# A change to a kernel

A Trainium2 kernel in Tile for eight cores. Each change is traced through the code before it is run; then its result is given, and at the end why.

## The inputs

From the reference program:

~~~python
kernel_name = 'mk_prb_d1_jaxref_r8_0ba156'
~~~

The reference program's inputs, by name, type and shape, before any split over the cores:

~~~text
L0_attn_X: bfloat16 [2, 1024, 256]
L0_attn_W_in: bfloat16 [256, 768]
L0_attn_b_in: bfloat16 [768]
L0_attn_W_out: bfloat16 [256, 256]
L0_attn_b_out: bfloat16 [256]
L0_attn_gamma: bfloat16 [256]
L0_attn_beta: bfloat16 [256]
L0_ffn_gate_w: bfloat16 [16, 256]
L0_ffn_w_gate: bfloat16 [16, 256, 176]
L0_ffn_w_up: bfloat16 [16, 256, 176]
L0_ffn_w_down: bfloat16 [16, 176, 256]
L0_ffn_sw_gate: bfloat16 [256, 352]
L0_ffn_sw_up: bfloat16 [256, 352]
L0_ffn_sw_down: bfloat16 [352, 256]
~~~

## The kernel

This version passes the check below.

~~~python
import numpy as np
import ml_dtypes
import concourse.bass as bass
from concourse import mybir
from concourse.libnrt import PhysicalAddress, physical_to_logical_core_id
from concourse.replica_groups import get_dma_mask_from_physical
BF = mybir.dt.bfloat16
F32 = mybir.dt.float32
ALU = mybir.AluOpType
ACTF = mybir.ActivationFunctionType
AX = mybir.AxisListType
ET = mybir.EngineType
EPS = 1e-5
S = 32
CH = ((0, 128), (128, 128), (256, 96))
def input_shard_spec():
    return {}
def _tables():
    c = np.zeros((128, 512), np.float32)
    p = np.arange(128)
    c[:, 0:512] = np.repeat(np.arange(32) - 32, 16)[None, :]
    hit = (p[:, None] % 64) == (p[None, :] // 2)
    d = np.zeros((8, 128, 520), np.float32)
    d[:, :, 264:392] = 0.5 * hit
    d[:, :, 392:520] = np.where(p[None, :] % 2 == 0, 1.0, -1.0) * hit
    inv = 1.0 / 10000.0 ** (np.arange(0, 128, 2) / 128.0)
    for r in range(8):
        th = 2.0 * (p * 8 + r)[:, None] * inv[None, :]
        d[r, :, 0:64] = 0.5 * np.cos(th)
        d[r, :, 64:128] = -0.5 * np.cos(th)
        d[r, :, 128:192] = -0.5 * np.sin(th)
        d[r, :, 192:256] = -0.5 * np.sin(th)
        d[r, :, 256:264] = np.arange(8)[None, :] < r
    bf = ml_dtypes.bfloat16
    return c.astype(bf), d.astype(bf)
def _rank(arm):
    return arm.logical % 8
def _phys(arm):
    first = int(arm) % 128 - int(arm) % 8
    return {physical_to_logical_core_id(q, arm.node_id_4) % 8: q for q in range(first, first + 8)}
def kernel(tc, ins, outs):
    nc = tc.nc
    V, G, A, T, SP = nc.vector, nc.gpsimd, nc.scalar, nc.tensor, nc.sync
    out = outs[0]
    ctab, dtab = _tables()
    ctab_d = nc.inline_tensor(ctab, name="ctab")
    dtab_d = nc.inline_tensor(dtab, name="dtab")
    with tc.sbuf_pool(name="sb", bufs=1) as sb, tc.psum_pool(name="ps", bufs=1) as ps:
        def st(shape, name, dt=BF):
            return sb.tile(shape, dt, name=name)
        def pt(name, shape, tag, bufs, dt=F32):
            return ps.tile(shape, dt, name=name, tag=tag, bufs=bufs)
        x = [st([128, 256], "x%d" % k) for k in range(2)]
        ident = st([128, 128], "ident")
        ct = st([128, 512], "ct")
        gw = st([16, 256], "gw")
        gbq = st([128, 6], "gbq")
        brow = st([128, 768], "brow")
        win = st([128, 2, 768], "win")
        dtt = st([128, 520], "dtt")
        swg = st([128, 2, 352], "swg")
        swu = st([128, 2, 352], "swu")
        wg = st([128, 2, 2, 176], "wg")
        wu = st([128, 2, 2, 176], "wu")
        wd = st([88, 2, 2, 256], "wd")
        swd = st([128, 3, 256], "swd")
        wout = st([128, 2, 256], "wout")
        xr = [st([128, 8, 2, S], "xr%d" % e) for e in range(2)]
        mall = st([128, 8, 32], "mall")
        aall = st([128, 8, 6], "aall", F32)
        yr = [st([128, 2, 256], "yr%d" % e) for e in range(2)]
        om = [st([128, 256], "om%d" % k) for k in range(2)]
        oall = [st([128, 8, 256], "oall%d" % k) for k in range(2)]
        ustr_t = st([128, 128], "ustr")
        ustr = ustr_t[:]
        iota = ct[:, 0:512].rearrange("p (s e) -> p s e", e=16)
        with tc.manual_schedule(engines={ET.PE, ET.DVE, ET.Activation, ET.Pool, ET.SP}):
            ones_t = st([128, 128], "ones")
            ones = ones_t[:]
            V.memset(ones, 1.0)
            V.memset(brow[:], 0.0)
            mhalf = st([128, 4], "mhalf", F32)
            V.memset(mhalf[:], -0.5)
            xv = ins["L0_attn_X"].rearrange("k (p r) d -> r k p d", r=8)
            A.preload_act_table(ACTF.Silu)
            G.affine_select(ident[:], ones, [[-1, 128]], ALU.is_equal, 0.0, base=0, channel_multiplier=1)
            G.affine_select(ustr, ones, [[1, 128]], ALU.is_gt, 0.0, base=0, channel_multiplier=-1)
            with nc.allow_non_contiguous_dma("tiny column vectors"):
                G.dma_start(out=gbq[:, 0:2], in_=ins["L0_attn_gamma"].rearrange("(t p) -> p t", p=128))
                G.dma_start(out=gbq[:, 2:4], in_=ins["L0_attn_beta"].rearrange("(t p) -> p t", p=128))
            for arm in tc.SwitchCoreId([ET.SP, ET.Activation], n=128):
                r = _rank(arm)
                SP.dma_start(out=x[0][:], in_=xv[r, 0])
                A.dma_start(out=gw[:], in_=ins["L0_ffn_gate_w"][:, :])
                SP.dma_start(out=x[1][:], in_=xv[r, 1])
                A.dma_start(out=ct[:], in_=ctab_d[:, :])
                SP.dma_start(out=win[:], in_=ins["L0_attn_W_in"].rearrange("(t p) n -> p t n", p=128))
                A.dma_start(out=brow[0:1, 0:512], in_=ins["L0_attn_b_in"][256:768].rearrange("(o n) -> o n", o=1))
                SP.dma_start(out=wg[:], in_=ins["L0_ffn_w_gate"][2 * r:2 * r + 2].rearrange("e (p t) i -> p e t i", t=2))
                SP.dma_start(out=wu[:], in_=ins["L0_ffn_w_up"][2 * r:2 * r + 2].rearrange("e (p t) i -> p e t i", t=2))
                SP.dma_start(out=dtt[:], in_=dtab_d[r, :, :])
                SP.dma_start(out=wd[:], in_=ins["L0_ffn_w_down"][2 * r:2 * r + 2].rearrange("e (m p) n -> p e m n", p=88))
        with tc.manual_schedule(engines={ET.PE, ET.DVE, ET.Activation, ET.Pool, ET.SP}), \
                tc.collective(replica_groups=[list(range(8))], sems=8,
                              shared_outs=[xr[0][:], xr[1][:], mall[:], aall[:], yr[0][:], yr[1][:], oall[0][:], oall[1][:]]) as cc:
            def fill(dst, n, width):
                for _ in range(n):
                    T.matmul(dst[:, 0:width], ones, ones.unsqueeze(1).broadcast_to([128, width // 128, 128]) if width > 128 else ones[:, 0:width],
                             start=True, stop=True)
            wt = pt("warm", [128, 512], "mm", 4)
            fill(wt, 4, 512)
            fill(wt, 1, 128)
            xT = [st([128, 2, 128], "xT%d" % k) for k in range(2)]
            gT = st([128, 2, 16], "gT")
            bst = st([128, 2, 6], "bst", F32)
            mv = st([128, 2, 2], "mv", F32)
            vv = st([128, 2, 2], "vv", F32)
            rr = st([128, 2, 2], "rr", F32)
            lgs = st([128, 2, 16], "lgs", F32)
            m8 = st([128, 2, 8], "m8", F32)
            mask = st([128, 2, 16], "mask")
            xn = [st([128, 256], "xn%d" % k) for k in range(2)]
            xnn = [st([128, 256], "xnn%d" % k) for k in range(2)]
            base = [st([128, 256], "base%d" % k, F32) for k in range(2)]
            th = st([128, 16], "th", F32)
            nb = st([128, 1], "nb", F32)
            ex = st([128, 16], "ex", F32)
            em = st([128, 16], "em", F32)
            E4 = st([128, 1], "E4", F32)
            Z = st([128, 1], "Z", F32)
            den = st([128, 1], "den", F32)
            w = st([128, 16], "w")
            mtmp = st([128, 8, 16], "mtmp")
            mixf = st([128, 2, 128], "mixf", F32)
            def xpose(k):
                tp = pt("xTp", [128, 2, 128], "tr", 2, BF)
                for t in range(2):
                    T.transpose(tp[:, t, :], x[k][:, t * 128:(t + 1) * 128], ident[:])
                A.copy(xT[k][:], tp[:])
            def mean_var(k):
                V.bn_aggr(mv[:, k, :], bst[:, k, :])
            def var_eps(k):
                V.tensor_scalar(vv[:, k, 0:1], mv[:, k, 1:2], EPS, None, ALU.add)
                V.tensor_scalar(vv[:, k, 1:2], mv[:, k, 1:2], 1.0 + EPS, EPS * EPS, ALU.mult, ALU.add)
            V.bn_stats(bst[:, 0, :], x[0][:])
            xpose(0)
            gps = pt("gps", [128, 2, 16], "tr", 2, BF)
            for t in range(2):
                T.transpose(gps[:, t, :], gw[:, t * 128:(t + 1) * 128], ident[0:16, 0:16])
            mean_var(0)
            V.tensor_scalar(gT[:], gps[:], -0.5, None, ALU.mult)
            var_eps(0)
            for i in range(2):
                G.tensor_tensor(rr[:, 0, i:i + 1], vv[:, 0, i:i + 1], mhalf[:, 0:1], ALU.pow)
            lg = [pt("lg0", [128, 512], "sm", 2), None]
            def logits_mm(k, dst):
                for t in range(2):
                    T.matmul(dst, xT[k][:, t, :], gT[:, t, :], start=(t == 0), stop=(t == 1))
            fill(lg[0], 1, 256)
            for t in range(2):
                T.matmul(lg[0][:, 16:32], ones, gT[:, t, :], start=(t == 0), stop=(t == 1))
            logits_mm(0, lg[0][:, 0:16])
            xpose(1)
            sgs = st([128, 16], "sgs", F32)
            V.bn_stats(bst[:, 1, :], x[1][:])
            V.tensor_copy(sgs[:], lg[0][:, 16:32])
            mean_var(1)
            V.scalar_tensor_tensor(lgs[:, 0], sgs[:], mv[:, 0, 0:1], lg[0][:, 0:16], ALU.mult, ALU.subtract)
            V.tensor_scalar(vv[:, 1, 0:1], mv[:, 1, 1:2], EPS, None, ALU.add)
            V.max(m8[:, 0, :], lgs[:, 0, :])
            V.tensor_scalar(vv[:, 1, 1:2], mv[:, 1, 1:2], 1.0 + EPS, EPS * EPS, ALU.mult, ALU.add)
            V.tensor_tensor(mask[:, 0], lgs[:, 0], m8[:, 0, 3:4].broadcast_to([128, 16]), ALU.is_ge)
            G.tensor_tensor(rr[:, 1, :], vv[:, 1, :], mhalf[:, 0:2], ALU.pow)
            rk = pt("rk", [128, 512], "sm", 2)
            fill(rk, 3, 256)
            T.matmul(rk[:, 0:16], ustr, mask[:, 0, :], start=True, stop=True)
            lg[1] = pt("lg1", [128, 16], "sm", 2)
            logits_mm(1, lg[1][:])
            V.tensor_scalar(xn[0][:], x[0][:], mv[:, 0, 0:1], rr[:, 0, 0:1], ALU.subtract, ALU.mult)
            lrm = st([128, 16], "lrm")
            V.scalar_tensor_tensor(lrm[:], mask[:, 0], -float(S), rk[:, 0:16], ALU.mult, ALU.add)
            V.scalar_tensor_tensor(lgs[:, 1], sgs[:], mv[:, 1, 0:1], lg[1][:], ALU.mult, ALU.subtract)
            oh = st([128, S, 16], "oh")
            V.tensor_tensor(oh[:], lrm[:].unsqueeze(1).broadcast_to([128, S, 16]), iota, ALU.is_equal)
            V.tensor_scalar(xnn[0][:], x[0][:], mv[:, 0, 0:1], rr[:, 0, 1:2], ALU.subtract, ALU.mult)
            G.tensor_tensor(base[0][:], x[0][:], xn[0][:], ALU.add)
            V.tensor_scalar(xnn[1][:], x[1][:], mv[:, 1, 0:1], rr[:, 1, 1:2], ALU.subtract, ALU.mult)
            gbf = st([128, 6], "gbf", F32)
            V.tensor_copy(gbf[:, 0:4], gbq[:, 0:4])
            V.scalar_tensor_tensor(nb[:], m8[:, 0, 0:1], -1.0, rr[:, 0, 0:1], ALU.mult, ALU.mult)
            xs = [st([128, 8, 2, S], "xs%d" % e) for e in range(2)]
            for e in range(2):
                gp = [pt("gp%d%d" % (e, t), [128, 8, S], "mm", 4) for t in range(2)]
                if e == 0:
                    fill(gp[0][:].rearrange("p r s -> p (r s)"), 4, 256)
                for t in range(2):
                    T.matmul(gp[t][:], xn[0][:, t::2], oh[:, :, e::2].rearrange("p s r -> p r s"), start=True, stop=True)
                A.copy(xs[e][:, :, 0, :], gp[0][:])
                V.tensor_copy(xs[e][:, :, 1, :], gp[1][:])
                if e == 0:
                    V.memset(swg[0:1, 0, 0:1], 0.0)
                    SP.dma_start(out=swg[:], in_=ins["L0_ffn_sw_gate"].rearrange("(t p) n -> p t n", p=128))
                    SP.dma_start(out=swu[:], in_=ins["L0_ffn_sw_up"].rearrange("(t p) n -> p t n", p=128))
                    SP.dma_start(out=wout[:], in_=ins["L0_attn_W_out"].rearrange("(t p) n -> p t n", p=128))
                    SP.dma_start(out=swd[:, 0:2], in_=ins["L0_ffn_sw_down"][0:256].rearrange("(m p) n -> p m n", p=128))
                    SP.dma_start(out=swd[0:96, 2], in_=ins["L0_ffn_sw_down"][256:352])
                    SP.dma_start(out=brow[0:1, 512:768], in_=ins["L0_attn_b_out"].rearrange("(o n) -> o n", o=1))
                inc = cc.remote_dma_broadcast_einops(
                    xr[e][:].rearrange("p r t s -> p (r t s)"), xs[e][:].rearrange("p r t s -> p (r t s)"),
                    remote_sem=cc.sems[e], rearrange="R p (S f) -> S p (R f)")
                cc.wait_inc(cc.sems[e], inc, acquire=[xr[e][:]])
            xnT = st([128, 2, 2, 128], "xnT")
            xaT = st([128, 2, 2, 128], "xaT")
            xap = []
            for k in range(2):
                tp = pt("xap%d" % k, [128, 2, 128], "tr", 2, BF)
                xap.append(tp)
                for t in range(2):
                    T.transpose(tp[:, t], xnn[k][:, t * 128:(t + 1) * 128], ident[:])
            for t in range(2):
                A.activation(xaT[:, t, 0], xap[0][:, t], ACTF.Identity, scale=gbf[:, t:t + 1], bias=gbf[:, 2 + t:3 + t])
                V.tensor_scalar(xaT[:, t, 1], xap[1][:, t], gbf[:, t:t + 1], gbf[:, 2 + t:3 + t], ALU.mult, ALU.add)
            V.max(m8[:, 1, :], lgs[:, 1, :])
            V.tensor_scalar(xn[1][:], x[1][:], mv[:, 1, 0:1], rr[:, 1, 0:1], ALU.subtract, ALU.mult)
            V.tensor_tensor(mask[:, 1], lgs[:, 1], m8[:, 1, 3:4].broadcast_to([128, 16]), ALU.is_ge)
            inc = cc.remote_dma_broadcast_einops(
                mall[:].rearrange("p r f -> p (r f)"), mask[:].rearrange("p k e -> p (k e)"),
                remote_sem=cc.sems[2], repeat="R p f -> S p (R f)")
            cc.wait_inc(cc.sems[2], inc, acquire=[mall[:]])
            A.activation(th[:], lgs[:, 0], ACTF.Tanh, scale=rr[:, 0, 0:1], bias=nb[:, 0:1])
            def xnT_k(k):
                tp = pt("xnp", [128, 2, 128], "tr", 2, BF)
                for t in range(2):
                    T.transpose(tp[:, t], xn[k][:, t * 128:(t + 1) * 128], ident[:])
                V.tensor_copy(xnT[:, :, k], tp[:])
            kv = [st([128, 2, 2, 128], "kv%d" % k) for k in range(2)]
            ss = st([128, 2, 2], "ss", F32)
            sqj = st([128, 2, 2, 128], "sqj")
            Dt = [st([128, 3, 128], "Dt%d" % k) for k in range(2)]
            Gt = [st([128, 2, 128], "Gt%d" % k) for k in range(2)]
            ssq = st([128, 2], "ssq", F32)
            sden = st([128, 2], "sden")
            def rotcols(ap):
                return ap.rearrange("p (v h f j) -> p v h j f", v=2, h=2, j=2)[:, :, 0]
            def passcols(ap):
                return ap.rearrange("p (v h d) -> p v h d", v=2, h=2)[:, :, 1]
            def keyval_mm(k):
                kp = pt("kp%d" % k, [128, 2, 2, 128], "mm", 4)
                for h, sel in ((0, passcols), (1, rotcols)):
                    T.matmul(kp[:, h], ones, sel(brow[:, 0:512]), start=True, stop=False)
                    for t in range(2):
                        T.matmul(kp[:, h], xaT[:, t, k], sel(win[:, t, 256:768]), start=False, stop=(t == 1))
                return kp
            def square(k, v, kp):
                if v == 0:
                    A.activation(sqj[:, 0], kp[:, :, v, :], ACTF.Square, accum_out=ss[:, k, v:v + 1])
                else:
                    V.scalar_tensor_tensor(sqj[:, 1], kv[k][:, :, v, :], 1.0, kv[k][:, :, v, :], ALU.mult, ALU.mult, accum_out=ss[:, k, v:v + 1])
            def prods(k, E):
                E.tensor_tensor(Dt[k][:, 0:2], kv[k][:, :, 0], kv[k][:, :, 1], ALU.mult)
                for j in range(2):
                    E.tensor_tensor(Dt[k][:, 2, j * 64:(j + 1) * 64], kv[k][:, 1, 0, j * 64:(j + 1) * 64],
                                    kv[k][:, 1, 1, (1 - j) * 64:(2 - j) * 64], ALU.mult)
                E.tensor_tensor(Gt[k][:], Dt[k][:, 1:3], dtt[:, 0:256].rearrange("p (a b) -> p a b", a=2), ALU.mult)
            def norms(k):
                V.tensor_tensor(ssq[:, k:k + 1], ss[:, k, 0:1], ss[:, k, 1:2], ALU.mult)
                G.tensor_tensor(sden[:, k:k + 1], ssq[:, k:k + 1], mhalf[:, 0:1], ALU.pow)
            mid = [st([88, 2, 256], "mid%d" % e) for e in range(2)]
            sge = [st([88, 2, 256], "sge%d" % e) for e in range(2)]
            ys = [st([128, 2, 256], "ys%d" % e) for e in range(2)]
            def expert_up(e):
                pg = pt("epg%d" % e, [88, 2, 256], "mm", 4)
                pu = pt("epu%d" % e, [88, 2, 256], "mm", 4)
                for dst, w_ in ((pg, wg), (pu, wu)):
                    for m in range(2):
                        for t in range(2):
                            T.matmul(dst[:, m], w_[:, e, t, m * 88:(m + 1) * 88], xr[e][:, :, t, :].rearrange("p r (g s) -> p g r s", g=2),
                                     start=(t == 0), stop=(t == 1))
                return pg, pu
            def expert_act(e, pgu):
                A.activation(sge[e][:], pgu[0][:], ACTF.Silu)
                V.tensor_tensor(mid[e][:], sge[e][:], pgu[1][:], ALU.mult)
            def expert_down(e):
                yp = [pt("yp%d%d" % (e, g), [128, 256], "mm", 4) for g in range(2)]
                for g in range(2):
                    for m in range(2):
                        T.matmul(yp[g][:], mid[e][:, m, g * 128:(g + 1) * 128], wd[:, e, m, :], start=(m == 0), stop=(m == 1))
                A.copy(ys[e][:, 0], yp[0][:])
                V.tensor_copy(ys[e][:, 1], yp[1][:])
                inc = cc.remote_dma_broadcast_einops(
                    yr[e][:].rearrange("p g d -> p (g d)"), ys[e][:].rearrange("p g d -> p (g d)"),
                    remote_sem=cc.sems[3 + e], rearrange="R (S s) f -> S (s R) f")
                cc.wait_inc(cc.sems[3 + e], inc, acquire=[yr[e][:]])
            mids = st([128, 3, 256], "mids")
            sgs_ = st([128, 3, 256], "sgsh")
            def shared(c, tag="mm", bufs=4):
                c0, cn = CH[c]
                pgs = [pt("pgu%d%d" % (c, i), [128, 256], tag, bufs) for i in range(2)]
                for i, wt_ in ((0, swg), (1, swu)):
                    for t in range(2):
                        T.matmul(pgs[i][0:cn], wt_[:, t, c0:c0 + cn], xnT[:, t].rearrange("p k n -> p (k n)"), start=(t == 0), stop=(t == 1))
                A.activation(sgs_[0:cn, c], pgs[0][0:cn], ACTF.Silu)
                return pgs[1]
            def shared_mul(c, pu):
                cn = CH[c][1]
                V.tensor_tensor(mids[0:cn, c], sgs_[0:cn, c], pu[0:cn], ALU.mult)
            with nc.allow_non_contiguous_dma("tiny column vectors"):
                G.dma_start(out=gbq[:, 4:6], in_=ins["L0_attn_b_in"][0:256].rearrange("(t p) -> p t", p=128))
            G.tensor_tensor(base[1][:], x[1][:], xn[1][:], ALU.add)
            kp0 = keyval_mm(0)
            kp1 = keyval_mm(1)
            V.tensor_scalar(ex[:], th[:], -1.0, 1.0, ALU.mult, ALU.add)
            A.copy(kv[0][:], kp0[:])
            prods(0, G)
            square(0, 0, kp0)
            V.reciprocal(ex[:], ex[:])
            square(0, 1, kp0)
            xnT_k(0)
            V.scalar_tensor_tensor(ex[:], th[:], 1.0, ex[:], ALU.add, ALU.mult)
            xnT_k(1)
            e0 = expert_up(0)
            A.copy(kv[1][:], kp1[:])
            V.tensor_tensor(ssq[:, 0:1], ss[:, 0, 0:1], ss[:, 0, 1:2], ALU.mult)
            G.tensor_tensor(sden[:, 0:1], ssq[:, 0:1], mhalf[:, 0:1], ALU.pow)
            V.tensor_tensor(em[:], ex[:], mask[:, 0], ALU.mult)
            V.reduce_sum(Z[:], ex[:], axis=AX.X)
            A.activation(sge[0][:], e0[0][:], ACTF.Silu)
            square(1, 1, kp1)
            V.reduce_sum(E4[:], em[:], axis=AX.X)
            square(1, 0, kp1)
            e1 = expert_up(1)
            V.tensor_tensor(Dt[1][:, 0:2], kv[1][:, :, 0], kv[1][:, :, 1], ALU.mult)
            V.scalar_tensor_tensor(den[:], Z[:], 1e-20, E4[:], ALU.mult, ALU.add)
            for j in range(2):
                V.tensor_tensor(Dt[1][:, 2, j * 64:(j + 1) * 64], kv[1][:, 1, 0, j * 64:(j + 1) * 64],
                                kv[1][:, 1, 1, (1 - j) * 64:(2 - j) * 64], ALU.mult)
            V.tensor_tensor(ssq[:, 1:2], ss[:, 1, 0:1], ss[:, 1, 1:2], ALU.mult)
            G.tensor_tensor(sden[:, 1:2], ssq[:, 1:2], mhalf[:, 0:1], ALU.pow)
            V.reciprocal(den[:], den[:])
            V.tensor_tensor(Gt[1][:], Dt[1][:, 1:3], dtt[:, 0:256].rearrange("p (a b) -> p a b", a=2), ALU.mult)
            A.activation(sge[1][:], e1[0][:], ACTF.Silu)
            V.tensor_tensor(mid[0][:], sge[0][:], e0[1][:], ALU.mult)
            s0 = shared(0, "tr", 2)
            V.tensor_scalar(em[:], em[:], den[:, 0:1], None, ALU.mult)
            V.tensor_tensor(mid[1][:], sge[1][:], e1[1][:], ALU.mult)
            G.tensor_tensor(mtmp[:], mall[:, :, 0:16], dtt[:, 256:264].unsqueeze(2).broadcast_to([128, 8, 16]), ALU.mult)
            G.tensor_copy(mixf[:], dtt[:, 264:520].rearrange("p (a b) -> p a b", a=2))
            aps = pt("aps", [128, 3, 2], "sm", 2)
            gr = pt("gr", [128, 16], "sm", 2)
            for q in range(8):
                T.matmul(gr[:], ustr, mall[:, q, 0:16], start=(q == 0), stop=False)
            for k in range(2):
                s1 = sden[:, k:k + 1]
                T.matmul(aps[:, 0, k:k + 1], Dt[k][:, 1], s1, start=True, stop=True)
                T.matmul(aps[:, 1, k:k + 1], Gt[k][:, 0], s1, start=True, stop=False)
                T.matmul(aps[:, 1, k:k + 1], Gt[k][:, 1], s1, start=False, stop=True)
                T.matmul(aps[:, 2, k:k + 1], Dt[k][:, 0], s1, start=True, stop=True)
            apart = st([128, 6], "apart", F32)
            V.tensor_copy(apart[:], aps[:].rearrange("p t k -> p (t k)"))
            inc = cc.remote_dma_broadcast_einops(
                aall[:].rearrange("p r f -> p (r f)"), apart[:], remote_sem=cc.sems[5], repeat="R p f -> S p (R f)")
            cc.wait_inc(cc.sems[5], inc, acquire=[aall[:]])
            shared_mul(0, s0)
            expert_down(0)
            for q in range(8):
                T.matmul(gr[:], ident[:], mtmp[:, q, :], start=False, stop=(q == 7))
            s1_ = shared(1, "tr", 2)
            V.scalar_tensor_tensor(w[:], gr[:], 128.0, em[:], ALU.is_lt, ALU.mult)
            expert_down(1)
            shared_mul(1, s1_)
            s2 = shared(2)
            ohw = st([128, S * 16], "ohw")
            V.tensor_tensor(ohw[:].rearrange("p (s e) -> p s e", e=16), oh[:], w[:].unsqueeze(1).broadcast_to([128, S, 16]), ALU.mult)
            asum = st([128, 6], "asum", F32)
            V.reduce_sum(asum[:], aall[:].rearrange("p r f -> p f r"), axis=AX.X)
            V.tensor_copy(gbf[:, 4:6], gbq[:, 4:6])
            shared_mul(2, s2)
            qp = [pt("qp%d" % t2, [128, 256], "mm", 4) for t2 in range(2)]
            for t2 in (1, 0):
                for t in range(2):
                    T.matmul(qp[t2][:], win[:, t, t2 * 128:(t2 + 1) * 128], xaT[:, t].rearrange("p k n -> p (k n)"), start=(t == 0), stop=(t == 1))
            apx = pt("apx", [128, 2], "sm", 2)
            T.matmul(apx[:], mixf[:, 0], asum[:, 0:2], start=True, stop=False)
            T.matmul(apx[:], mixf[:, 1], asum[:, 2:4], start=False, stop=True)
            asc = st([128, 2, 2], "asc", F32)
            bqa = st([128, 2], "bqa", F32)
            V.tensor_scalar(asc[:, 1], asum[:, 4:6], 0.5, 0.5, ALU.mult, ALU.add)
            V.tensor_scalar(asc[:, 0], apx[:], 0.5, 0.5, ALU.mult, ALU.add)
            V.tensor_scalar(bqa[:], asc[:, 1], gbf[:, 5:6], None, ALU.mult)
            qa = [st([128, 2, 128], "qa%d" % k) for k in range(2)]
            fin = [None, None]
            for k in (1, 0):
                cols = slice(k * 128, (k + 1) * 128)
                A.activation(qa[k][:, 1], qp[1][:, cols], ACTF.Identity, scale=asc[:, 1, k:k + 1], bias=bqa[:, k:k + 1])
                V.tensor_scalar(qa[k][:, 0], qp[0][:, cols], gbf[:, 4:5], asc[:, 0, k:k + 1], ALU.add, ALU.mult)
            ohT = st([128, 2, 2, 128], "ohT")
            for k in (1, 0):
                cols = slice(k * 128, (k + 1) * 128)
                fin[k] = pt("fin%d" % k, [128, 256], "mm", 4)
                T.matmul(fin[k][:], ones, brow[:, 512:768], start=True, stop=False)
                for c, (c0, cn) in enumerate(CH):
                    T.matmul(fin[k][:], mids[0:cn, c, cols], swd[0:cn, c, :], start=False, stop=False)
                for t in range(2):
                    T.matmul(fin[k][:], qa[k][:, t], wout[:, t, :], start=False, stop=(k == 1 and t == 1))
                if k == 1:
                    V.tensor_tensor(om[1][:], fin[1][:], base[1][:], ALU.add)
                    tp3 = pt("tp3", [128, 2, 2, 128], "tr", 2, BF)
                    for e in range(2):
                        for g in range(2):
                            T.transpose(tp3[:, e, g, :], ohw[:, g * 256 + e:(g + 1) * 256:2], ident[:])
                    A.copy(ohT[:], tp3[:])
            for e in range(2):
                for g in range(2):
                    T.matmul(fin[0][:], ohT[:, e, g, :], yr[e][:, g, :], start=False, stop=(e == 1 and g == 1))
            V.tensor_tensor(om[0][:], fin[0][:], base[0][:], ALU.add)
            for arm in tc.SwitchCoreId([ET.Pool, ET.SP], n=128):
                r, phys = _rank(arm), _phys(arm)
                to = PhysicalAddress.from_phys(phys[0], node_id=arm.node_id_4)
                for k in (1, 0):
                    cc.remote_dma(oall[k][:, r, :], om[k][:], remote_sem=cc.sems[6 + k], pid=to.pnc, routing_id=to.rid,
                                  dma_engine_mask=get_dma_mask_from_physical(int(arm) % 128, phys[0]))
                if r == 0:
                    inc = sum(bin(get_dma_mask_from_physical(q, phys[0])).count("1") for q in phys.values())
                    for k in (1, 0):
                        cc.wait_inc(cc.sems[6 + k], inc, acquire=[oall[k][:]])
                        SP.dma_start(out=out[k].rearrange("(p r) d -> p r d", r=8), in_=oall[k][:])
~~~

## The check

Each version is built for the chip and then run in the instruction-level simulator with its race detector on. The run must end, and the outputs must be finite and agree with the reference within bounds. A version can fail by a data race, a semaphore race, a deadlock, NaN or inf, wrong values, a read of memory that it has not written, or a refusal by the build. The simulator fills memory that was never written with NaN and refuses most reads of bytes that still belong to an earlier tile. Tile gives a tile its slot at its first write; tiles of one tag take their slots in the order in which the code first writes them, while other ready work may be reordered; a deadlock over slots is found when the kernel is built.

## Change 1, to the kernel above

~~~diff
--- before.py
+++ after.py
@@ -12,13 +12,14 @@
 ET = mybir.EngineType
 EPS = 1e-5
 S = 32
+CAP = 128
 CH = ((0, 128), (128, 128), (256, 96))
 def input_shard_spec():
     return {}
 def _tables():
     c = np.zeros((128, 512), np.float32)
     p = np.arange(128)
-    c[:, 0:512] = np.repeat(np.arange(32) - 32, 16)[None, :]
+    c[:, 0:512] = np.repeat(np.where(np.arange(32) < 12, np.arange(32), 200) - 32, 16)[None, :]
     hit = (p[:, None] % 64) == (p[None, :] // 2)
     d = np.zeros((8, 128, 520), np.float32)
     d[:, :, 264:392] = 0.5 * hit
@@ -346,9 +347,11 @@
             G.tensor_tensor(mtmp[:], mall[:, :, 0:16], dtt[:, 256:264].unsqueeze(2).broadcast_to([128, 8, 16]), ALU.mult)
             G.tensor_copy(mixf[:], dtt[:, 264:520].rearrange("p (a b) -> p a b", a=2))
             aps = pt("aps", [128, 3, 2], "sm", 2)
-            gr = pt("gr", [128, 16], "sm", 2)
+            gr = pt("gr", [128, 2, 16], "sm", 2)
             for q in range(8):
-                T.matmul(gr[:], ustr, mall[:, q, 0:16], start=(q == 0), stop=False)
+                T.matmul(gr[:, 1], ones, mall[:, q, 0:16], start=(q == 0), stop=(q == 7))
+            for q in range(8):
+                T.matmul(gr[:, 0], ustr, mall[:, q, 0:16], start=(q == 0), stop=False)
             for k in range(2):
                 s1 = sden[:, k:k + 1]
                 T.matmul(aps[:, 0, k:k + 1], Dt[k][:, 1], s1, start=True, stop=True)
@@ -363,9 +366,20 @@
             shared_mul(0, s0)
             expert_down(0)
             for q in range(8):
-                T.matmul(gr[:], ident[:], mtmp[:, q, :], start=False, stop=(q == 7))
+                T.matmul(gr[:, 0], ident[:], mtmp[:, q, :], start=False, stop=(q == 7))
             s1_ = shared(1, "tr", 2)
-            V.scalar_tensor_tensor(w[:], gr[:], 128.0, em[:], ALU.is_lt, ALU.mult)
+            V.scalar_tensor_tensor(w[:], gr[:, 0], float(CAP), em[:], ALU.is_lt, ALU.mult)
+            wres = st([128, 2, 16], "wres", F32)
+            left = st([128, 16], "left", F32)
+            nleft = st([128, 1], "nleft", F32)
+            V.scalar_tensor_tensor(wres[:, 0], lrm[:], -20.0, w[:], ALU.is_ge, ALU.mult)
+            V.scalar_tensor_tensor(left[:], gr[:, 1], float(CAP), wres[:, 0], ALU.is_lt, ALU.add, accum_out=nleft[:])
+            nlb = st([128, 1], "nlb")
+            V.tensor_scalar(nlb[:], nleft[:], 0.0, None, ALU.is_gt)
+            nlp = pt("nlp", [128, 1], "sm", 2)
+            T.matmul(nlp[:], ones, nlb[:], start=True, stop=True)
+            flag = st([1, 1], "flag", mybir.dt.int32)
+            V.tensor_copy(flag[:], nlp[0:1, :])
             expert_down(1)
             shared_mul(1, s1_)
             s2 = shared(2)
@@ -403,12 +417,57 @@
                 for t in range(2):
                     T.matmul(fin[k][:], qa[k][:, t], wout[:, t, :], start=False, stop=(k == 1 and t == 1))
                 if k == 1:
-                    V.tensor_tensor(om[1][:], fin[1][:], base[1][:], ALU.add)
                     tp3 = pt("tp3", [128, 2, 2, 128], "tr", 2, BF)
                     for e in range(2):
                         for g in range(2):
                             T.transpose(tp3[:, e, g, :], ohw[:, g * 256 + e:(g + 1) * 256:2], ident[:])
                     A.copy(ohT[:], tp3[:])
+            rest = nc.values_load(flag[0:1, 0:1], engines=(ET.PE, ET.DVE, ET.Activation, ET.SP), min_val=0, max_val=128)
+            with tc.If(rest > 0):
+                V.scalar_tensor_tensor(nb[:], m8[:, 1, 0:1], -1.0, rr[:, 1, 0:1], ALU.mult, ALU.mult)
+                A.activation(th[:], lgs[:, 1], ACTF.Tanh, scale=rr[:, 1, 0:1], bias=nb[:, 0:1])
+                V.tensor_scalar(ex[:], th[:], -1.0, 1.0, ALU.mult, ALU.add)
+                V.reciprocal(ex[:], ex[:])
+                V.scalar_tensor_tensor(ex[:], th[:], 1.0, ex[:], ALU.add, ALU.mult)
+                V.tensor_tensor(em[:], ex[:], mask[:, 1], ALU.mult)
+                V.reduce_sum(Z[:], ex[:], axis=AX.X)
+                V.reduce_sum(E4[:], em[:], axis=AX.X)
+                V.scalar_tensor_tensor(den[:], Z[:], 1e-20, E4[:], ALU.mult, ALU.add)
+                V.reciprocal(den[:], den[:])
+                V.tensor_scalar(em[:], em[:], den[:, 0:1], None, ALU.mult)
+                V.tensor_tensor(mtmp[:], mall[:, :, 16:32], dtt[:, 256:264].unsqueeze(2).broadcast_to([128, 8, 16]), ALU.mult)
+                gr1 = pt("gr1", [128, 16], "sm", 2)
+                for q in range(8):
+                    T.matmul(gr1[:], ustr, mall[:, q, 16:32], start=(q == 0), stop=False)
+                for q in range(8):
+                    T.matmul(gr1[:], ones, mall[:, q, 0:16], start=False, stop=False)
+                for q in range(8):
+                    T.matmul(gr1[:], ident[:], mtmp[:, q, :], start=False, stop=(q == 7))
+                V.scalar_tensor_tensor(wres[:, 1], gr1[:], float(CAP), em[:], ALU.is_lt, ALU.mult)
+                fwg = st([128, 2, 176], "fwg")
+                fwu = st([128, 2, 176], "fwu")
+                fwd = st([88, 2, 256], "fwd")
+                fsg = st([88, 256], "fsg")
+                fmid = st([88, 2, 256], "fmid")
+                fpg = pt("fpg", [88, 256], "mm", 4)
+                fpu = pt("fpu", [88, 256], "mm", 4)
+                fys = [pt("fy%d" % k, [128, 256], "tr", 2) for k in range(2)]
+                for e in range(16):
+                    SP.dma_start(out=fwg[:], in_=ins["L0_ffn_w_gate"][e].rearrange("(t p) i -> p t i", p=128))
+                    SP.dma_start(out=fwu[:], in_=ins["L0_ffn_w_up"][e].rearrange("(t p) i -> p t i", p=128))
+                    SP.dma_start(out=fwd[:], in_=ins["L0_ffn_w_down"][e].rearrange("(m p) n -> p m n", p=88))
+                    for m in range(2):
+                        for dst, w_ in ((fpg, fwg), (fpu, fwu)):
+                            for t in range(2):
+                                T.matmul(dst[:], w_[:, t, m * 88:(m + 1) * 88], xnT[:, t].rearrange("p k n -> p (k n)"), start=(t == 0), stop=(t == 1))
+                        A.activation(fsg[:], fpg[:], ACTF.Silu)
+                        V.tensor_tensor(fmid[:, m], fsg[:], fpu[:], ALU.mult)
+                    for k in range(2):
+                        fy = fys[k]
+                        for m in range(2):
+                            T.matmul(fy[:], fmid[:, m, k * 128:(k + 1) * 128], fwd[:, m, :], start=(m == 0), stop=(m == 1))
+                        V.scalar_tensor_tensor(base[k][:], fy[:], wres[:, k, e:e + 1], base[k][:], ALU.mult, ALU.add)
+            V.tensor_tensor(om[1][:], fin[1][:], base[1][:], ALU.add)
             for e in range(2):
                 for g in range(2):
                     T.matmul(fin[0][:], ohT[:, e, g, :], yr[e][:, g, :], start=False, stop=(e == 1 and g == 1))
~~~

### Trace

1. The hunks in order.
 - A constant `CAP = 128`; the `ctab` row becomes s-32 for s<12 and 168 for s>=12.
 - `gr` grows to [128, 2, 16] (tag "sm"), with eight extra matmuls from `ones` into `gr[:, 1]`; the old group moves to `gr[:, 0]`.
 - The `w` line uses `CAP`. New tiles `wres`, `left`, `nleft`, `nlb`, `nlp` (tag "sm") and `flag` (int32).
 - The `om[1]` add moves below a new block.
 - `values_load` on four engines and `tc.If(rest > 0)`: weights for batch 1, `gr1` ("sm"), a loop over 16 experts with `fpg`/`fpu` ("mm"), `fy0`/`fy1` ("tr"), and additions into `base[k]`.

2. Table. `lrm = -32*mask + rk`. A chosen token of local rank 0 gives -32, rank 11 gives -21, rank 12 gives -20, rank 127 gives 95; an unchosen one gives 0 to 127. Could an unchosen token hit a slot? Slots 0..11 hold -32..-21, all below 0, and slots 12..31 hold 168, above 127. All these integers are exact in bf16. Slots 12..31 therefore stay zero, and `xs` is still fully written. Chosen tokens of rank >= 12 lose the fast path.

3. Who takes those tokens? `wres[:, 0]` is `(lrm >= -20) * w`. Rank 11 is excluded (-21) and rank 12 included (-20): no overlap and no hole. Unchosen tokens pass the comparison, but `w` contains `em`, which carries `mask[:, 0]`, so they add zero. The two halves partition the weight exactly.

4. `gr` bank. The `gr[:, 1]` group runs q=0 start through q=7 stop, then `gr[:, 0]` starts and clears the bits of the bank. The Trainium skill (PSUM) says a `first_mm` clears bits, not data, over the whole bank, so a group still open there would lose its sum. Is one open? `gr[:, 1]` is complete, and its data stays. No later start hits this bank before the `ident` matmuls, since `aps` is a separate tile with its own padded bank. Both columns hold.

5. "sm" slots, two of them, by first write: lg0, rk, lg1, gr, aps, nlp, apx, gr1. The first `gr` matmuls precede those of `aps`. `nlp` can take the slot of `aps`, whose last reader `apart` is earlier on Vector. `apx` takes the slot of `gr`, last read by `left`. `gr1` takes that of `nlp`, last read by the `flag` copy. Every release comes before the first write of the next user.

6. Does the early `nlp` matmul close a cycle? On PE it follows `shared(1, "tr", 2)` and precedes `expert_down(1)`. It waits for `nlb` on Vector, which waits for `left`, `wres`, `w` and the finished `gr`. Vector's earlier work (`shared_mul(0)`, the `ys[0]` copy) needs only earlier PE matmuls and Silu. `pgu10` and `pgu11` need `shared_mul(0)`, also earlier. There is no backward edge.

7. Flag. `left` is `(gr[:, 1] < 128) + wres`, with one PSUM input, and `accum_out` sums per partition; `square` uses the same instruction and needs that sum. `nlb` is 0 or 1, and `ones` sums it to 0..128, inside `max_val=128`. The copy casts to int32 at [1, 1]. The predicate covers leftover batch-0 tokens, and any expert with fewer than 128 batch-0 tokens, the only case in which batch 1 can win a place. Skipping is correct when it is zero.

8. Is the block entered? 128 tokens with 4 choices over 16 experts gives about 32 per expert per core, and about 16 survive the global cap of 128. Ranks 12 to 15 are then commonly live, so the block very likely runs and its values matter.

9. "mm" (4) in the block: the preceding first writes are pgu20, pgu21, qp0, qp1, fin1, fin0. Both `fin` tiles stay live past the block, leaving the slots of `qp0` and `qp1`, whose last readers are the `qa` lines above. "tr" (2): pgu10, pgu11, tp3, fy0, fy1. `tp3` is read by `A.copy(ohT[:], tp3[:])` before the block; pgu11 by `shared_mul(1, s1_)`. Two slots are free. The total stays 4+2+2 = 8 banks.

10. `fin[0]` is open across the block: does a start inside clear its bits? All starts in the block go to other tiles, hence other banks, so the later `yr` matmuls still accumulate.

11. Batch-1 weights. `nb`, `th`, `ex`, `em`, `Z`, `E4` and `den` repeat the batch-0 formulas with index 1; `m8[:, 1]`, `lgs[:, 1]`, `rr[:, 1]` and `mask[:, 1]` were all written earlier. The old contents of `em` were last read by `w`, and of `mtmp` by the `ident` matmuls; Tile tracks both across engines. `gr1` adds earlier partitions of batch 1, all batch-0 counts, and lower ranks at the same partition, matching token order k, p, r. `mtmp` moves from Pool to Vector, with SBUF operands, legal.

12. Expert loop. e=0, m=0: `fwg[:, t, 0:88]` is loaded as "(t p)", and `xnT[:, t]` comes from columns t*128..t*128+127, so the contraction matches. The "(p t)" form of `wg` pairs with `t::2`, a different path. `fwd` is "(m p)" with p=88, as `fmid` is. m=1 rewrites `fpg` after Silu reads it; e=1 reloads `fwg` after PE reads it; e=15 is the last. These are tracked dependencies on named tiles. `fy[k]` has tokens on partitions, as `base[k]` and `wres[:, k, e]` do. `wres[:, 1]` is written inside the block before its read.

13. Output. The `om[1]` add now follows the updates of `base[1]`, and the `om[0]` add already did. Pool's `remote_dma` reads `om` afterwards. Pool has no instruction in the block, so lacking the register there does no evident harm. No remote send or wait is written in the block, so cores that differ in the branch cannot skip a signal.

14. Weighing. Extra SBUF is about 5 KiB per partition beside modest tiles. The riskiest access is the conditional itself, with `fin[0]` open and `base` updated in it; separate banks and the moved `om[1]` line close that. What remains is how the builder treats an `If` with four registers under a manual schedule, which no printed line contradicts. The forecast is a pass.

Verdict before the run: it passes the check (chance of passing: 75 in 100).

### Result

The version passed the check.

## Why change 1 passed

A near version deadlocked:

~~~text
concourse.bass_interp.DeadlockException: Deadlock detected!
Tile fpg_1854 (needed by I-1807, BassTileConditionalBlock from kernel.py::426) is waiting for a slot of tag 'mm' of pool 'ps' (bufs=4); only 2 of that tag's slots are held (by fin0_1787, fin1_1774), but this control-flow block can't start until as many are free as its body uses.
If the tiles on a line above must be live at the same time, raise bufs= for their tag or give some of them another tag.
Core 0, ins I-2283, InstTensorTensor from kernel.py::469 deadlocked waiting for instruction I-2282, InstTensorScalarPtr from kernel.py::468 to complete in instruction I-2283
[cut]
~~~

From that version to this one:

~~~diff
--- before.py
+++ after.py
@@ -450,4 +450,7 @@
                 fsg = st([88, 256], "fsg")
                 fmid = st([88, 2, 256], "fmid")
+                fpg = pt("fpg", [88, 256], "mm", 4)
+                fpu = pt("fpu", [88, 256], "mm", 4)
+                fys = [pt("fy%d" % k, [128, 256], "tr", 2) for k in range(2)]
                 for e in range(16):
                     SP.dma_start(out=fwg[:], in_=ins["L0_ffn_w_gate"][e].rearrange("(t p) i -> p t i", p=128))
@@ -455,6 +458,4 @@
                     SP.dma_start(out=fwd[:], in_=ins["L0_ffn_w_down"][e].rearrange("(m p) n -> p m n", p=88))
                     for m in range(2):
-                        fpg = pt("fpg", [88, 256], "mm", 4)
-                        fpu = pt("fpu", [88, 256], "mm", 4)
                         for dst, w_ in ((fpg, fwg), (fpu, fwu)):
                             for t in range(2):
@@ -463,5 +464,5 @@
                         V.tensor_tensor(fmid[:, m], fsg[:], fpu[:], ALU.mult)
                     for k in range(2):
-                        fy = pt("fy", [128, 256], "tr", 2)
+                        fy = fys[k]
                         for m in range(2):
                             T.matmul(fy[:], fmid[:, m, k * 128:(k + 1) * 128], fwd[:, m, :], start=(m == 0), stop=(m == 1))
~~~

The place most likely to break is the slots of tag "mm" at `with tc.If(rest > 0):`. `fin[1]` and `fin[0]` are first written before the block, and their last accesses, the `om[1]` add and the `yr` matmuls with the `om[0]` add, come after it. They hold two of four slots throughout.

The rule comes from the message: the block "can't start until as many are free as its body uses". Here `fpg = pt("fpg", [88, 256], "mm", 4)` and its `fpu` twin stand before `for e in range(16):`. The body therefore uses two "mm" tiles, reused over 32 passes, and two slots are free once the `qa` lines have read `qp0` and `qp1`.

The near version called `pt` for both inside `for m in range(2):`, giving 16 × 2 × 2 = 64 tile objects of tag "mm". Its message names `fpg_1854`, needed by the conditional block I-1807, with slots held by fin0 and fin1. Those two cannot be released before a block that they outlive, so the build finds a deadlock. How many slots the builder demanded for the 64 tiles is not printed, but the block still waited with only two of the four held, so it was more than the two left free. The near version also created its 32 `fy` tiles of tag "tr" inside the loop; the printed lines of the message do not name that tag. That deadlock gives no program.

On a chip. No chip run of this version is shown, and a pass in the simulator leaves that open.

The trace in hindsight. The forecast was right. Step 9 decided it: two "mm" slots held by the `fin` tiles, two left for `fpg` and `fpu`. It treated the block like straight-line code and did not find the rule that a conditional needs its body's slots free at entry, so the placement of `pt` outside the loops went unnamed.

Step 6, "`pgu10` and `pgu11` need `shared_mul(0)`": `pgu10` can take the slot of `pgu00`, freed by its Silu; only `pgu11` needs `shared_mul(0, s0)`.

Step 9, "qp0, qp1, fin1": `for t2 in (1, 0)` first writes `qp1`, then `qp0`. Step 14, "about 5 KiB": the new SBUF tiles add up to about 4 KiB per partition, of which `fwg`, `fwu`, `fwd`, `fsg` and `fmid` take 3968 bytes; nothing turned on it.

Step 8 rested on an estimate of the data. The result settles step 14's doubt that this builder accepts the `If`.

To carry over. When a Tile conditional is added between a PSUM tile's first write and its last use, count per tag the slots held across it by tiles that the body does not use, as by `fin` here, and for a tag with such slots compare the free ones with the tiles that the body creates, including every `pt` call repeated by an unrolled loop.
